# A change to a kernel

A Trainium2 kernel in raw Bass. Each change is traced through the code before it is run; then its result is given, and at the end why.

## The inputs

From the reference program:

~~~python
kernel_name = 'mk_conv_seq_d4_conv_nchw256_r4_f172ab'
~~~

The reference program's inputs, by name, type and shape:

~~~text
x: float32 [8, 64, 16, 16]
L0_conv_Wq: float32 [8, 64]
L0_conv_bq: float32 [8]
L0_conv_Wk: float32 [8, 64]
L0_conv_bk: float32 [8]
L0_conv_Wv: float32 [32, 64]
L0_conv_bv: float32 [32]
L0_conv_Wo: float32 [64, 32]
L0_conv_bo: float32 [64]
L0_conv_gamma: float32 [1]
L1_conv_Wq: float32 [8, 64]
L1_conv_bq: float32 [8]
L1_conv_Wk: float32 [8, 64]
L1_conv_bk: float32 [8]
L1_conv_Wv: float32 [64, 64]
L1_conv_bv: float32 [64]
L2_conv_gamma0: float32 [64]
L2_conv_beta0: float32 [64]
L2_conv_w0: float32 [64, 64, 3, 3]
L2_conv_gamma1: float32 [64]
L2_conv_beta1: float32 [64]
L2_conv_w1: float32 [64, 64, 3, 3]
L3_conv_weight: float32 [4, 4, 16]
L3_conv_bias: float32 [4, 16]
~~~

## The kernel

This version passes the check below. Parts that the changes do not touch are left out, as marked.

~~~python
from contextlib import ExitStack
import concourse.bass as bass
import numpy as np
from concourse import mybir
F32 = mybir.dt.float32
F16 = mybir.dt.float16
BF16 = mybir.dt.bfloat16
U32 = mybir.dt.uint32
ALU = mybir.AluOpType
ACT = mybir.ActivationFunctionType
AX = mybir.AxisListType
P = 128
B, C, H, W = 8, 64, 16, 16
G = 2
PAIRS = B // G
N = H * W
CH = N // P
FREE = PAIRS * N
LAYERS = 2
ITERS = LAYERS * PAIRS
CQ = C // 8
CV = C // 2
PARTS = ((0, 0), (0, 1), (1, 0), (1, 1), (0, 2), (2, 0), (1, 2), (2, 1))
SPLIT = 3
BLOCK = 32
PART_ROWS = (0, 64, 96)
TAPS = 9
WP = W + 2
HALF = 512
Q = 4
CJ = C // Q
NTOT = B * N
BN_EPS = 1e-5
M2 = 2
WARM = (4, 13, 2, 14, 3, 15)
WARM_START = (6, 1, 2, 2)
E_SQUARE_MIN = 1e-37
FP16_ROOM = 128.0
(P_BQK0, P_BQK1, P_GAMMA, P_BO, P_BV0, P_BV1, P_BNG0, P_BNB0, P_BNG1, P_BNB1,
 P_BIAS3) = range(11)
P_W3 = 11
P_COLS = P_W3 + Q * Q
K_ID = 0
K_MH = K_ID + P
K_FIRST = K_MH + 1
K_AVG = K_FIRST
K_DIF = K_AVG + P
K_REP = K_DIF + P
K_ONES = K_REP + P
K_MASKJ = K_ONES + P
K_HOT = K_MASKJ + C
K_EXPO = K_HOT + Q
K_EPSN = K_EXPO + Q
K_OWN = K_EPSN + C
K_COLS = K_OWN + G * P
A_P0, A_V0, A_O0, A_P1, A_V1 = (P * n for n in range(5))
A_COLS = 5 * P
# ... lines 58 to 76 left out
def selectors():
    out = np.zeros((P, 3, P), np.float16)
    out[:, 0] = np.eye(P)
    for g in range(G):
        for n, pair in enumerate(PARTS):
            for o in range(2):
                for ch in range(CQ):
                    row = PART_ROWS[pair[o]] + (o * G + g) * CQ + ch
                    out[row, 1 + o, g * C + n * CQ + ch] = 1.0
    return out
def build(nc, x, attn_w, params, consts, select, conv_w, out):
    with ExitStack() as ctx:
        def sb(name, shape, dt=F32):
            return ctx.enter_context(nc.sbuf_tensor(name, shape, dt))
        def sem(name):
            return ctx.enter_context(nc.semaphore(name))
        xs = [sb(f"x{n}", [P, FREE]) for n in range(LAYERS + 1)]
        aw = sb("aw", [P, A_COLS])
        prm = sb("prm", [P, P_COLS])
        kst = sb("kst", [P, K_COLS])
        half = sb("half", [P, 3, P], F16)
        cw = [sb(f"cw{n}", [P, TAPS, C]) for n in range(2)]
        wv0 = sb("wv0", [P, P])
        const0 = sb("const0", [P, 1])
        gbo = sb("gbo", [P, 1])
        cut = sb("cut", [P, ITERS, N])
        qk = sb("qk", [P, ITERS, 2, N], BF16)
        vt = sb("vt", [P, 2, CH, P])
        negmax = sb("negmax", [P, 2, G * CH])
        total = sb("total", [P, 2, G * CH])
        lntot = sb("lntot", [P, 2, G * CH])
        shift = sb("shift", [P, 2, CH, P])
        shift_t = sb("shift_t", [P, 2, N], BF16)
        ones16 = sb("ones16", [P, P], BF16)
        probs = sb("probs", [P, 2, G, CH, N])
        stats = [sb(f"stats{n}", [P, 6 * k]) for n, k in ((0, PAIRS), (1, PAIRS), (2, 1))]
        mv = [sb(f"mv{n}", [P, 2]) for n in range(3)]
        npre = sb("npre", [P, 1])
        nxm = sb("nxm", [P, 1])
        nscale = sb("nscale", [P, 1])
        rstd = [sb(f"rstd{n}", [P, 1]) for n in range(2)]
# ... lines 118 to 153 left out
        banks = [ctx.enter_context(nc.psum_tensor(f"bank{n}", [P, HALF], F32)) for n in range(8)]
        pb_rep, pb_v, pb_pv = banks[0], banks[1], banks[3]
        pb_rows = pb_v[:, N:2 * N]
        pb_s, pb_t = [banks[n] for n in (2, 4, 5)], banks[6:8]
# ... lines 158 to 166 left out
        R_COL = 8
        pb_bias = banks[4]
        pb_means = banks[2]
        x_in = [sem(f"x_in{n}") for n in range(PAIRS)]
        p0_in, vo0_in, aw1_in = sem("p0_in"), sem("vo0_in"), sem("aw1_in")
        prm_in, id_in, half_in, kst_in = sem("prm_in"), sem("id_in"), sem("half_in"), sem("kst_in")
        cw_in = [sem(f"cw_in{n}") for n in range(2)]
        pads_set = sem("pads_set")
        wv0_mm, wv0_set, const0_set = sem("wv0_mm"), sem("wv0_set"), sem("const0_set")
        gbo_set = sem("gbo_set")
        proj_mm, part0_out = sem("proj_mm"), sem("part0_out")
        part1_out, part2_out = sem("part1_out"), sem("part2_out")
        rep_mm, qk_out = sem("rep_mm"), sem("qk_out")
        v_mm, v_out = sem("v_mm"), sem("v_out")
        s_mm, max_out = sem("s_mm"), sem("max_out")
        total_out, ln_out, shift_out = sem("total_out"), sem("ln_out"), sem("shift_out")
        shift0_out, shift1_out = sem("shift0_out"), sem("shift1_out")
        rows_mm, rows_out = sem("rows_mm"), sem("rows_out")
        shift_set, ones16_set = sem("shift_set"), sem("ones16_set")
        pow2_out = sem("pow2_out")
        t_mm, exp_out = sem("t_mm"), sem("exp_out")
        pv_mm, x_out = sem("pv_mm"), sem("x_out")
        dve_step, w3_set = sem("dve_step"), sem("w3_set")
        sign_out, taps_out = sem("sign_out"), sem("taps_out")
        wabs_out, e_mm = sem("wabs_out"), sem("e_mm")
        bn_v, pivot_set = sem("bn_v"), sem("pivot_set")
# ... lines 193 to 213 left out
        block = ctx.enter_context(nc.Block())
        def x_of(i):
            lay, b = divmod(i, PAIRS)
            return xs[lay][:, b * N:(b + 1) * N]
        def wait_x(eng, i):
            if i < PAIRS:
                eng.wait_ge(x_in[i], 16)
            else:
                eng.wait_ge(x_out, i - PAIRS + 1)
        def mixed(i):
            return pb_pv[:, 0:N] if i < ITERS - 1 else pb_v[:, 0:N]
        def lanes(g):
            return slice(g * C, (g + 1) * C)
        def quarter(q):
            return slice(q * N, (q + 1) * N)
        def proj(i):
            return (banks[7] if i in (1, 3) else pb_pv)[:, N:2 * N]
        def bias_of(i):
            return P_BQK0 if i < PAIRS else P_BQK1
        def tops(t):
            return t.bitcast(BF16)[:, 1::2]
        def shifts_of(i, part):
            return shift[:, i % 2].rearrange("p u (g c) -> p g u c", g=G)[:, :, :, part]
        def shift_tops(i, part):
            view = shift[:, i % 2].bitcast(BF16)
            return view.rearrange("p u (g c) -> p g u c", g=G)[:, :, :, 2 * part + 1]
        def padded(t, rows, q):
            return t[rows, q, 1:H + 1, 1:W + 1]
        def img(ap):
            return ap.rearrange("p (r w) -> p r w", r=H)
        @block.sync
        def _(sp):
            sp.dma_start(xs[0][:, quarter(0)], x[:, quarter(0)]).then_inc(x_in[0], 16)
            sp.dma_start(prm[:], params).then_inc(prm_in, 16)
            sp.dma_start(half[:], select).then_inc(half_in, 16)
            for b in range(2, PAIRS):
                sp.dma_start(xs[0][:, quarter(b)], x[:, quarter(b)]).then_inc(x_in[b], 16)
            sp.dma_start(aw[:, A_P1:], attn_w[:, A_P1:]).then_inc(aw1_in, 16)
            sp.dma_start(kst[:, 0:K_FIRST], consts[:, 0:K_FIRST]).then_inc(id_in, 16)
            for n in range(2):
# ... lines 254 to 258 left out
                sp.dma_start(out[:, 2 * k * N:2 * (k + 1) * N].rearrange("p (a n) -> p a n", a=2),
                             res[:, 2 * k:2 * (k + 1)]).then_inc(stored, 16)
            sp.wait_ge(stored, 16 * 2)
        @block.gpsimd
        def _(pool):
            zeroed = [t[:].rearrange("p b r w -> p (b r w)").bitcast(U32) for t in conv_in[0] + conv_in[1]]
            nc.gpsimd.memset(shift[:], 0.0).then_inc(shift_set, 1)
            nc.gpsimd.memset(ones16[:], 1.0).then_inc(ones16_set, 1)
            for some in zeroed:
                nc.gpsimd.memset(some, 0).then_inc(pads_set, 1)
            def later_parts(i):
                pool.wait_ge(part0_out, i + 1)
                pool.wait_ge(part2_out, i)
                some = cut[PART_ROWS[1]:P, i]
                nc.gpsimd.tensor_tensor(some, some, tops(some), ALU.subtract).then_inc(part1_out, 1)
                pool.wait_ge(part1_out, i + 1)
                some = cut[PART_ROWS[2]:P, i]
                nc.gpsimd.tensor_tensor(some, some, tops(some), ALU.subtract).then_inc(part2_out, 1)
            def shifts(i):
                pool.wait_ge(ln_out, i + 1)
                pool.wait_ge(part2_out, min(i + 3, ITERS))
                if i == 0:
                    pool.wait_ge(shift_set, 1)
                if i >= 2:
                    pool.wait_ge(rows_mm, i - 1)
                nc.gpsimd.tensor_tensor(shifts_of(i, 0), negmax[:, i % 2].rearrange("p (g u) -> p g u", g=G),
                                        lntot[:, i % 2].rearrange("p (g u) -> p g u", g=G),
                                        ALU.subtract).then_inc(shift0_out, 1)
                pool.wait_ge(shift0_out, i + 1)
                nc.gpsimd.tensor_tensor(shifts_of(i, 1), shifts_of(i, 0), shift_tops(i, 0),
                                        ALU.subtract).then_inc(shift1_out, 1)
                pool.wait_ge(shift1_out, i + 1)
                nc.gpsimd.tensor_tensor(shifts_of(i, 2), shifts_of(i, 1), shift_tops(i, 1),
                                        ALU.subtract).then_inc(shift_out, 1)
            pool.wait_ge(pads_set, len(zeroed))
            later_parts(1)
# ... lines 295 to 298 left out
            for i in range(1, ITERS):
# ... lines 300 to 303 left out
                if i == 5:
                    pool.wait_ge(prm_in, 16)
                    pool.wait_ge(x_out, PAIRS)
                    nc.gpsimd.tensor_scalar(base[:], x_of(ITERS - 1), prm[:, P_BV1:P_BV1 + 1], 1.0,
                                            ALU.add, ALU.mult).then_inc(base_out, 1)
                    pool.wait_ge(base_out, 1)
            pool.wait_ge(id_in, 16)
# ... lines 311 to 316 left out
            for n in range(2):
# ... lines 318 to 326 left out
                pool.wait_ge(shift_part, n + 1)
                nc.gpsimd.tensor_tensor(bn_b[n][:], bn_t[n][:, 5:6], bn_b[n][:], ALU.subtract).then_inc(shift0_set, 1)
                pool.wait_ge(shift0_set, n + 1)
                for q in range(1, PAIRS):
# ... lines 331 to 335 left out
                    nc.gpsimd.tensor_tensor(padded(conv_in[n][1], lanes(0), q), img(act32[lanes(1), quarter(q)]),
                                            padded(conv_in[n][1], lanes(1), q), ALU.subtract).then_inc(lo1_out, 1)
            pool.wait_ge(lo1_out, 2 * (PAIRS - 1))
            expo = [kst[:, K_EXPO + q:K_EXPO + q + 1] for q in range(Q)]
# ... lines 340 to 349 left out
        def _(act):
            act.dma_start(aw[:, A_P0:A_V0], attn_w[:, A_P0:A_V0]).then_inc(p0_in, 16)
            act.dma_start(xs[0][:, quarter(1)], x[:, quarter(1)]).then_inc(x_in[1], 16)
            act.dma_start(aw[:, A_V0:A_P1], attn_w[:, A_V0:A_P1]).then_inc(vo0_in, 16)
            nc.scalar.preload_act_table_set("natural_log_exp_and_others")
            act.wait_ge(prm_in, 16)
            def value_weights():
                nc.scalar.activation(gbo[:], prm[:, P_BO:P_BO + 1], ACT.Identity,
                                     scale=prm[:, P_GAMMA:P_GAMMA + 1]).then_inc(gbo_set, 1)
                act.wait_ge(wv0_mm, 1)
                nc.scalar.activation(wv0[:], pb_e[:, 0:P], ACT.Identity,
                                     scale=prm[:, P_GAMMA:P_GAMMA + 1]).then_inc(wv0_set, 1)
                act.wait_ge(gbo_set, 1)
                nc.scalar.activation(const0[:], pb_e[:, P:P + 1], ACT.Identity, scale=prm[:, P_GAMMA:P_GAMMA + 1],
                                     bias=gbo[:]).then_inc(const0_set, 1)
            def sum_exps(i, g, t):
                if i >= 2:
                    act.wait_ge(shift_out, i - 1)
                act.wait_ge(max_out, 2 * i + g + 1)
                n = g * CH + t
                part = pb_s[(2 * i + g) % 3][:, t * N:(t + 1) * N]
                nc.scalar.activation(part, part, ACT.Exp,
                                     bias=negmax[:, i % 2, n:n + 1],
                                     accum_out=total[:, i % 2, n:n + 1]).then_inc(total_out, 1)
            def logs(i):
                act.wait_ge(total_out, 2 * CH * (i + 1))
                nc.scalar.activation(lntot[:, i % 2, :], total[:, i % 2, :], ACT.Ln).then_inc(ln_out, 1)
            def exps(i, g):
                if i >= 2:
                    act.wait_ge(pv_mm, i - 1)
                act.wait_ge(t_mm, 2 * i + g + 1)
                nc.scalar.activation(probs[:, i % 2, g], pb_t[g][:].rearrange("p (t n) -> p t n", t=CH),
                                     ACT.Exp).then_inc(exp_out, 1)
            def shift_rows(i):
                act.wait_ge(rows_mm, i + 1)
                if i >= 2:
                    act.wait_ge(t_mm, 2 * (i - 1))
                nc.scalar.activation(shift_t[:, i % 2, :], pb_rows, ACT.Identity).then_inc(rows_out, 1)
            value_weights()
            for g in range(G):
                for t in range(CH):
                    sum_exps(0, g, t)
            logs(0)
            for i in range(ITERS):
                if i + 1 < ITERS:
                    sum_exps(i + 1, 0, 0)
                    sum_exps(i + 1, 0, 1)
                    sum_exps(i + 1, 1, 0)
                shift_rows(i)
                if i + 1 < ITERS:
                    sum_exps(i + 1, 1, 1)
# ... lines 401 to 409 left out
            act.wait_ge(last_stats, 1)
            nc.scalar.activation(xs[LAYERS][:, quarter(PAIRS - 1)], mixed(ITERS - 1), ACT.Identity).then_inc(x_last, 1)
            act.wait_ge(x_last, 1)
            for n in range(2):
# ... lines 414 to 417 left out
                for g, hi_out in enumerate((hi0_out, hi1_out)):
                    rows = lanes(g)
                    nc.scalar.activation(padded(conv_in[n][g], rows, 0), img(z0[n][rows]), ACT.Relu,
                                         scale=rstd[n][rows], bias=beta[rows]).then_inc(hi_out, 1)
                act.wait_ge(shift0_set, n + 1)
                for q in range(1, PAIRS):
# ... lines 424 to 427 left out
                    nc.scalar.activation(act32[:, quarter(q)], src, ACT.Relu, scale=bn_s[n][:],
                                         bias=bn_b[n][:]).then_inc(act_out, 1)
                    if q >= 2:
                        rows = lanes(1)
                        nc.scalar.activation(padded(conv_in[n][1], rows, q), img(src[rows]), ACT.Relu,
                                             scale=bn_s[n][rows], bias=bn_b[n][rows]).then_inc(hi1_out, 1)
            act.wait_ge(comb_mm, 3)
            act.wait_ge(pivot_set, 2)
            nc.scalar.activation(npre[:], pb_small[:, 0:1], ACT.Identity, scale=nscale[:],
                                 bias=nxm[:]).then_inc(pre_out, 1)
            act.wait_ge(pre_out, 1)
            for q in range(PAIRS):
                nc.scalar.activation(xc[:, quarter(q)], xs[LAYERS][:, quarter(q)], ACT.Identity,
                                     bias=npre[:]).then_inc(xc_out, 1)
            for q in range(PAIRS):
                act.wait_ge(yt_mm, q + 1)
                nc.scalar.activation(yt[:, 2 * q:2 * q + 2],
                                     pb_yt[q % 2][:, 0:2 * P].rearrange("p (k g c) -> p k g c", k=2, g=G),
                                     ACT.Identity).then_inc(yt_out, 1)
            act.wait_ge(sum_mm, 1)
            nc.scalar.activation(dmean[:], pb_bias[:, 0:1], ACT.Identity, scale=-2.0 / NTOT).then_inc(dmean_out, 1)
            act.wait_ge(dmean_out, 1)
            for q in range(2):
                nc.scalar.activation(zc[:, quarter(q)], yc[:, quarter(q)], ACT.Identity,
                                     bias=dmean[:]).then_inc(zc_out, 1)
            act.wait_ge(root_out, 1)
            for n in range(2):
# ... lines 455 to 458 left out
            for q in range(2, PAIRS):
                nc.scalar.activation(zc[:, quarter(q)], yc[:, quarter(q)], ACT.Identity,
                                     bias=dmean[:]).then_inc(zc_out, 1)
            for k in range(0, PAIRS, 2):
                act.wait_ge(fin_mm, k + 1)
                nc.scalar.activation(res[:, k], pb_out[k][:, 0:N], ACT.Identity,
                                     bias=prm[:, P_BIAS3:P_BIAS3 + 1]).then_inc(res_act, 1)
        @block.tensor
        def _(pe):
            mm = nc.tensor.matmul
            ident = kst[:, K_ID:K_ID + P]
            def value_weights():
                pe.wait_ge(vo0_in, 16)
                pe.wait_ge(prm_in, 16)
                mm(pb_e[:, 0:P], aw[0:C, A_V0:A_V0 + P], aw[0:C, A_O0:A_O0 + P], start=True, stop=True)
                mm(pb_e[:, P:P + 1], aw[0:C, A_O0:A_O0 + P], prm[0:C, P_BV0:P_BV0 + 1],
                   start=True, stop=True).then_inc(wv0_mm, 1)
            one = nc.const_aps.tensor(1.0, (P, 1), BF16)
            filler, filled = one.to_broadcast([P, P]), one.to_broadcast([P, HALF])
            def keep_warm(count, bank=pb_warm):
                for _ in range(count):
                    mm(bank[:], filler, filled, start=True, stop=True)
            def project(i):
                wait_x(pe, i)
                if i in (0, PAIRS):
                    pe.wait_ge(p0_in if i == 0 else aw1_in, 16)
                if i >= 2:
                    pe.wait_ge(part0_out, i - 1 if i < PAIRS else i)
                w = A_P0 if i < PAIRS else A_P1
                mm(proj(i), aw[:, w:w + P], x_of(i), start=True, stop=True).then_inc(proj_mm, 1)
            def replicate(i):
                pe.wait_ge(part2_out, i + 1)
                if i == 0:
                    pe.wait_ge(half_in, 16)
                else:
                    pe.wait_ge(qk_out, i)
                for o in range(2):
                    last = mm(pb_rep[:, o * N:(o + 1) * N], half[:, 1 + o, :], tops(cut[:, i]), start=True, stop=True)
                last.then_inc(rep_mm, 1)
            def values(i):
                if i >= PAIRS:
                    wait_x(pe, i)
                if i >= 1:
                    pe.wait_ge(v_out, i)
                    pe.wait_ge(rows_out, i)
                if i == 0:
                    pe.wait_ge(wv0_set, 1)
                wv = wv0[:] if i < PAIRS else aw[:, A_V1:A_V1 + P]
                for t in range(CH):
                    last = mm(pb_v[:, t * P:(t + 1) * P], x_of(i)[:, t * P:(t + 1) * P], wv,
                              start=True, stop=True)
                last.then_inc(v_mm, 1)
            def scores(i):
                pe.wait_ge(qk_out, i + 1)
                for g in range(G):
                    unit = 2 * i + g
                    if unit >= 3:
                        pe.wait_ge(total_out, CH * (unit - 2))
                    if unit == 2:
                        pe.wait_ge(const0_set, 1)
                for t in range(CH):
                    for g in range(G):
                        rows = slice(C * g, C * (g + 1))
                        last = mm(pb_s[(2 * i + g) % 3][:, t * N:(t + 1) * N], qk[rows, i, 0, t * P:(t + 1) * P],
                                  qk[rows, i, 1, :], start=True, stop=True)
                        if t == CH - 1:
                            last.then_inc(s_mm, 1)
            def scores_t(i):
                if i == 0:
                    pe.wait_ge(part0_out, PAIRS)
                    pe.wait_ge(ones16_set, 1)
                else:
                    pe.wait_ge(exp_out, 2 * i)
                for t in range(CH):
                    for g in range(G):
                        rows = slice(C * g, C * (g + 1))
                        mm(pb_t[g][:, t * N:(t + 1) * N], qk[rows, i, 1, t * P:(t + 1) * P],
                           qk[rows, i, 0, :], start=(t == 0), stop=False, skip_group_check=True)
            def add_shifts(i):
                pe.wait_ge(rows_out, i + 1)
                for g in range(G):
                    rows = slice(C * g, C * (g + 1))
                    mm(pb_t[g][:].rearrange("p (t n) -> p t n", t=CH), ones16[rows, :],
                       shift_t[rows, i % 2, :].unsqueeze(1).to_broadcast([C, CH, N]),
                       start=False, stop=True, skip_group_check=True).then_inc(t_mm, 1)
            def shifts_to_rows(i):
                pe.wait_ge(shift_out, i + 1)
                pe.wait_ge(v_out, i + 1)
                tops = shift[:, i % 2].bitcast(BF16)
                for u in range(CH):
                    last = mm(pb_rows[:, u * P:(u + 1) * P], tops[:, u, 1::2], half[:, 0, :], start=True, stop=True)
                last.then_inc(rows_mm, 1)
            def mix(i, g):
                if g == 0:
                    pe.wait_ge(v_out, i + 1)
                    if i < ITERS - 1:
                        pe.wait_ge(part0_out, min(max(i + 4, PAIRS), ITERS))
                        if i >= 1:
                            pe.wait_ge(x_out, i)
# ... lines 558 to 563 left out
                for t in range(CH):
                    last = mm(mixed(i)[g * C:(g + 1) * C], vt[:, i % 2, t, g * C:(g + 1) * C],
                              probs[:, i % 2, g, t, :], start=(t == 0 and i < ITERS - 1), stop=(t == CH - 1),
                              skip_group_check=(i == ITERS - 1))
                if g == 1:
                    last.then_inc(pv_mm, 1)
            def weight_means():
                pe.wait_ge(kst_in, 16)
                pe.wait_ge(wabs_out, 2)
                pe.wait_ge(total_out, 2 * CH * (ITERS - 1))
                for n in range(2):
                    last = mm(pb_mean[:, n:n + 1], kst[:, K_ONES:K_ONES + P], wabs[n][:],
                              start=True, stop=True)
                last.then_inc(e_mm, 1)
            keep_warm(WARM_START[0], pb_t[0])
            project(0)
            project(1)
            keep_warm(WARM_START[1], pb_t[0])
            project(2)
            replicate(0)
            value_weights()
            keep_warm(WARM_START[2], pb_t[0])
            scores(0)
            replicate(1)
            project(3)
            values(0)
            keep_warm(WARM_START[3], pb_t[0])
            scores(1)
            for i in range(ITERS):
                scores_t(i)
                if i + 2 < ITERS:
                    replicate(i + 2)
                if i < ITERS - 1:
                    shifts_to_rows(i)
                if PAIRS <= i + 3 < ITERS:
                    project(i + 3)
                add_shifts(i)
                if i + 2 < ITERS:
                    scores(i + 2)
                if i + 1 < ITERS:
                    values(i + 1)
                if i == ITERS - 2:
                    weight_means()
# ... lines 607 to 609 left out
                mix(i, 1)
            def combine(n, some):
                for g in range(G):
                    last = mm(pb_small[:, (PAIRS * g + some.start) * 6:(PAIRS * g + some.stop) * 6],
                              kst[:, K_OWN + g * P:K_OWN + (g + 1) * P],
                              stats[n][:, some.start * 6:some.stop * 6], start=True, stop=True)
                if some.stop == PAIRS:
                    last.then_inc(comb_mm, 1)
            def conv_taps(n, q, some):
                for k in some:
                    dy, dx = divmod(k, 3)
                    for g in range(G):
                        last = mm(img(pb_conv[n][q][lanes(g), 0:N]), taps[n][:, k, :],
                                  conv_in[n][g][:, q, dy:dy + H, dx:dx + W],
                                  start=(k == 0), stop=(k == TAPS - 1))
                if k == TAPS - 1:
                    last.then_inc(conv_mm, 1)
            def inputs_ready(n, q):
                pe.wait_ge(lo0_out, n * PAIRS + q + 1)
                if q == 0:
                    pe.wait_ge(lo1_first, n + 1)
                else:
                    pe.wait_ge(lo1_out, n * (PAIRS - 1) + q)
            def conv(n, q):
                inputs_ready(n, q)
                conv_taps(n, q, range(TAPS))
            def transposed(q):
                pe.wait_ge(yc_out, q + 1)
                if q >= 2:
                    pe.wait_ge(yt_out, q - 1)
                for k in range(2):
                    col = (2 * q + k) * P
                    last = nc.tensor.transpose(pb_yt[q % 2][:, k * P:(k + 1) * P], yc[:, col:col + P], ident)
                last.then_inc(yt_mm, 1)
            def gram(q):
                pe.wait_ge(yt_out, q + 1)
                for k in range(2 * q, 2 * q + 2):
                    for g in range(G):
                        last = mm(pb_gram[lanes(g), 0:C], yt[:, k, g, 0:C], yt[:, k, g, :],
                                  start=(g == 1 and k == 0), stop=(k == FREE // P - 1), skip_group_check=True)
                if q == PAIRS - 1:
                    last.then_inc(gram_mm, 1)
            pe.wait_ge(x_out, ITERS - 1)
            pe.wait_ge(stats0_out, PAIRS - 1)
# ... lines 654 to 670 left out
            pe.wait_ge(bn_v, 1)
            mm(pb_small[:, 0:1], kst[:, K_AVG:K_AVG + P], mv[2][:, 0:1], start=True, stop=True).then_inc(comb_mm, 1)
            conv(1, 2)
            mm(pb_gram[lanes(0), 0:C], kst[0:C, K_ID:K_ID + C], kst[0:C, K_EPSN:K_EPSN + C],
# ... lines 675 to 687 left out
            pe.wait_ge(sum_out, 1)
            mm(pb_means[:, 0:Q], kst[:, K_REP:K_REP + P], sum_q[:], start=True, stop=True).then_inc(means_mm, 1)
            mm(pb_bias[:, 0:1], kst[:, K_AVG:K_AVG + P], sum_all[:], start=True, stop=True).then_inc(sum_mm, 1)
            pe.wait_ge(cov_out, 1)
            mm(pb_small[:, R_COL:R_COL + Q * Q], kst[:, K_REP:K_REP + P],
               cov_q[:].rearrange("p i r -> p (i r)"), start=True, stop=True).then_inc(cov_mm, 1)
            keep_warm(WARM[5])
            pe.wait_ge(fw_out, 1)
            weights = final_w[:].rearrange("p q j -> p (q j)")
            for k in range(0, PAIRS, 2):
                pe.wait_ge(zc_out, k + 2)
                for g in range(G):
                    for half_out in range(2):
                        last = mm(pb_out[k + g][lanes(half_out), 0:N], weights[lanes(g)],
                                  zc[lanes(g), quarter(k + half_out)], start=True, stop=True)
                    last.then_inc(fin_mm, 1)
        @block.vector
        def _(dve):
            ve = nc.vector
            steps = [0]
            def step(ins):
                ins.then_inc(dve_step, 1)
                steps[0] += 1
                dve.wait_ge(dve_step, steps[0])
            dve.wait_ge(prm_in, 16)
            def power_of_two(n):
                t, col = bn_t[n], (P_BNG0, P_BNG1)[n]
                step(ve.tensor_reduce(t[:, 0:1], prm[:, col:col + 2], AX.X, ALU.max, apply_absolute_value=True))
                step(ve.tensor_scalar(t[:, 1:2], t[:, 0:1], 1e-30, 1.0 / FP16_ROOM, ALU.max, ALU.mult))
                step(ve.tensor_scalar(t[:, 2:3].bitcast(U32), t[:, 1:2].bitcast(U32), 0x7F800000, None,
                                      ALU.bitwise_and))
                ve.reciprocal(t[:, 3:4], t[:, 2:3]).then_inc(pow2_out, 1)
                dve.wait_ge(pow2_out, n + 1)
                step(ve.tensor_scalar(t[:, 4:6], prm[:, col:col + 2], t[:, 3:4], None, ALU.mult))
            def weight_sum(n):
                dve.wait_ge(cw_in[n], 16)
                ve.tensor_reduce(wabs[n][:], cw[n][:], AX.XY, ALU.add,
                                 apply_absolute_value=True).then_inc(wabs_out, 1)
            def maxima(i, g):
                if i >= 2:
                    dve.wait_ge(shift_out, i - 1)
                dve.wait_ge(s_mm, 2 * i + g + 1)
                ve.tensor_reduce(negmax[:, i % 2, g * CH:(g + 1) * CH],
                                 pb_s[(2 * i + g) % 3][:].rearrange("p (t n) -> p t n", t=CH),
                                 AX.X, ALU.max, negate=True).then_inc(max_out, 1)
            def first_parts(i):
                dve.wait_ge(proj_mm, i + 1)
                bias = bias_of(i)
                ve.tensor_scalar(cut[:, i], proj(i), prm[:, bias:bias + 1], None, ALU.add).then_inc(part0_out, 1)
            def later_parts(i):
                dve.wait_ge(part0_out, i + 1)
                some = cut[PART_ROWS[1]:P, i]
                ve.tensor_tensor(some, some, tops(some), ALU.subtract).then_inc(part1_out, 1)
                dve.wait_ge(part1_out, i + 1)
                some = cut[PART_ROWS[2]:P, i]
                ve.tensor_tensor(some, some, tops(some), ALU.subtract).then_inc(part2_out, 1)
            def queries_keys(i):
                dve.wait_ge(rep_mm, i + 1)
                ve.tensor_copy(qk[:, i].rearrange("p o n -> p (o n)"), pb_rep[:]).then_inc(qk_out, 1)
            def values_out(i):
                dve.wait_ge(v_mm, i + 1)
                if i >= 2:
                    dve.wait_ge(pv_mm, i - 1)
                ve.tensor_copy(vt[:, i % 2],
                               pb_v[:, 0:CH * P].rearrange("p (t c) -> p t c", t=CH)).then_inc(v_out, 1)
            def add_shortcut(i):
                lay, b = divmod(i, PAIRS)
                dve.wait_ge(pv_mm, i + 1)
                if i == 0:
                    dve.wait_ge(const0_set, 1)
                const = const0[:] if lay == 0 else prm[:, P_BV1:P_BV1 + 1]
                cols = slice(b * N, (b + 1) * N)
                ve.scalar_tensor_tensor(xs[lay + 1][:, cols], mixed(i), const, xs[lay][:, cols],
                                        ALU.add, ALU.add).then_inc(x_out, 1)
            def statistics(b):
                dve.wait_ge(x_out, ITERS - PAIRS + b + 1)
                some = stats[0][:, 6 * b:6 * b + 6]
                ve.bn_stats(some, xs[LAYERS][:, b * N:(b + 1) * N]).then_inc(stats0_out if b else stats0_raw, 1)
                if b == 0:
                    dve.wait_ge(stats0_raw, 1)
                    ve.tensor_scalar(some[:, M2:M2 + 1], some[:, M2:M2 + 1], BN_EPS * PAIRS * N, None,
                                     ALU.add).then_inc(stats0_out, 1)
            first_parts(0)
            later_parts(0)
            first_parts(1)
            queries_keys(0)
            first_parts(2)
            maxima(0, 0)
            maxima(0, 1)
            queries_keys(1)
            first_parts(3)
            maxima(1, 0)
            maxima(1, 1)
            values_out(0)
            for i in range(ITERS):
                if i >= 1:
                    add_shortcut(i - 1)
                if i + 2 < ITERS:
                    queries_keys(i + 2)
                if i == 0:
                    power_of_two(0)
                if PAIRS <= i + 3 < ITERS:
# ... lines 790 to 801 left out
            ve.tensor_copy(tt[:, :, Q:2 * Q],
                           prm[:, P_W3:P_W3 + Q * Q].rearrange("p (i r) -> p i r", i=Q)).then_inc(w3_set, 1)
            dve.wait_ge(pv_mm, ITERS)
            ve.bn_stats(stats[0][:, 6 * 3:], mixed(ITERS - 1)).then_inc(last_stats, 1)
            dve.wait_ge(last_stats, 1)
            dve.wait_ge(kst_in, 16)
            def first_inputs(n):
                if n == 1:
                    dve.wait_ge(lo1_first, 1)
                step(ve.tensor_scalar(act32[:, quarter(0)], z0[n][:], rstd[n][:], bn_t[n][:, 5:6],
                                      ALU.mult, ALU.add))
                for g, (hi_out, lo_out) in enumerate(((hi0_out, lo0_out), (hi1_out, lo1_first))):
                    dve.wait_ge(hi_out, n * (PAIRS, PAIRS - 1)[g] + 1)
                    ve.scalar_tensor_tensor(padded(conv_in[n][g], lanes(1 - g), 0),
                                            img(act32[lanes(g), quarter(0)]), 0.0,
                                            padded(conv_in[n][g], lanes(g), 0),
                                            ALU.max, ALU.subtract).then_inc(lo_out, 1)
            def high_parts(n, q):
                dve.wait_ge(act_out, n * (PAIRS - 1) + q)
                if q == 1:
                    ve.tensor_copy(padded(conv_in[n][1], lanes(1), q),
                                   img(act32[lanes(1), quarter(q)])).then_inc(hi1_dve, 1)
                ve.tensor_copy(padded(conv_in[n][0], lanes(0), q),
                               img(act32[lanes(0), quarter(q)])).then_inc(hi0_out, 1)
            def low_part(n, q):
                dve.wait_ge(hi0_out, n * PAIRS + q + 1)
                ve.tensor_tensor(padded(conv_in[n][0], lanes(1), q), img(act32[lanes(0), quarter(q)]),
                                 padded(conv_in[n][0], lanes(0), q), ALU.subtract).then_inc(lo0_out, 1)
            def conv0_statistics(q):
                dve.wait_ge(conv_mm, q + 1)
                ve.bn_stats(stats[1][:, 6 * q:6 * q + 6], pb_conv[0][q][:, 0:N]).then_inc(stats_out, 1)
            for n in range(2):
# ... lines 834 to 850 left out
                if n == 0:
# ... lines 852 to 860 left out
                    ve.tensor_tensor(stats[1][:, M2:M2 + 1], stats[1][:, M2:M2 + 1], eps1[:],
                                     ALU.add).then_inc(eps1_set, 1)
                    conv0_statistics(1)
                    ve.tensor_scalar(nscale[:], emean[:, 1:2], -1.0, None, ALU.mult).then_inc(pivot_set, 1)
                    ve.tensor_scalar(nxm[:], mv[0][:, 0:1], -1.0, None, ALU.mult).then_inc(pivot_set, 1)
                    conv0_statistics(2)
                    conv0_statistics(3)
# ... lines 868 to 882 left out
            step(ve.tensor_reduce(sum_all[:], sums[:], AX.X, ALU.add))
            ve.tensor_scalar(sum_q[:], hot, sum_all[:], None, ALU.mult).then_inc(sum_out, 1)
            dve.wait_ge(gram_mm, 1)
            step(ve.tensor_tensor(gmask[:].rearrange("p q j -> p (q j)"), pb_gram[:, 0:C],
# ... lines 887 to 899 left out
            def products(j):
                left, cols = Q - 1 - j, 2 * Q - 1 - j
                row = tt[:, j:j + 1, j + 1:].to_broadcast([P, left, cols])
                lij = tt[:, j, j + 1:Q].unsqueeze(2).to_broadcast([P, left, cols])
                return tt[:, j + 1:, j + 1:], upd[:, j + 1:, j + 1:], row, lij
            below, some, row, lij = products(0)
            step(ve.tensor_tensor(some, row, lij, ALU.mult))
            ve.scalar_tensor_tensor(below, below, tt[:, 0, 0:1], some,
                                    ALU.mult, ALU.subtract).then_inc(pivot_out, 1)
            for j in range(1, Q - 1):
                below, some, row, lij = products(j)
                dve.wait_ge(pivot_out, j)
                step(ve.reciprocal(inv[:, j:j + 1], tt[:, j, j:j + 1]))
                step(ve.scalar_tensor_tensor(some, row, inv[:, j:j + 1], lij, ALU.mult, ALU.mult))
                ve.tensor_tensor(below, below, some, ALU.subtract).then_inc(pivot_out, 1)
            dve.wait_ge(pivot_out, Q - 1)
            dve.wait_ge(hot_out, 2)
# ... lines 917 to 924 left out
            for k in range(1, PAIRS, 2):
                dve.wait_ge(fin_mm, k + 1)
                ve.tensor_scalar(res[:, k], pb_out[k][:, 0:N], prm[:, P_BIAS3:P_BIAS3 + 1], None,
                                 ALU.add).then_inc(res_dve, 1)
def kernel(**inputs):
    import concourse.bacc as bacc
    from concourse.bass_utils import run_bass_kernel_spmd
    a = {name: np.asarray(v) for name, v in inputs.items()}
    def halves(m):
        return np.concatenate([m, m], axis=0)
    def diagonal(m, rows=C):
        out = np.zeros((P, P), m.dtype)
        out[0:m.shape[0], 0:m.shape[1]] = m
        out[rows:rows + m.shape[0], C:C + m.shape[1]] = m
        return out
    x = a["x"].reshape(G, PAIRS, C, N).transpose(0, 2, 1, 3).reshape(P, FREE)
    def projection(wq, wk):
        out = np.zeros((P, P // BLOCK, 2, G, CQ), wq.dtype)
        for g in range(G):
            rows = slice(g * C, (g + 1) * C)
            out[rows, :, 0, g] = wq.T[:, None, :]
            out[rows, :, 1, g] = wk.T[:, None, :]
        return out.reshape(P, P)
    attn_w = np.concatenate([
        projection(a["L0_conv_Wq"], a["L0_conv_Wk"]),
        diagonal(a["L0_conv_Wv"], CV), diagonal(a["L0_conv_Wo"].T, CV),
        projection(a["L1_conv_Wq"], a["L1_conv_Wk"]),
        diagonal(a["L1_conv_Wv"].T)], axis=1)
    params = np.zeros((P, P_COLS), np.float32)
    for lay, col in enumerate((P_BQK0, P_BQK1)):
        both = np.concatenate([a[f"L{lay}_conv_b{o}"] for o in "qqkk"])
        params[:, col] = np.concatenate([both] * (P // BLOCK))
    for g in range(G):
        params[g * CV:(g + 1) * CV, P_BV0] = a["L0_conv_bv"]
    params[:, P_GAMMA] = a["L0_conv_gamma"][0]
    for col, name in ((P_BO, "L0_conv_bo"), (P_BV1, "L1_conv_bv"), (P_BNG0, "L2_conv_gamma0"),
                      (P_BNB0, "L2_conv_beta0"), (P_BNG1, "L2_conv_gamma1"), (P_BNB1, "L2_conv_beta1")):
        params[:, col] = halves(a[name])
    params[:, P_BIAS3] = halves(a["L3_conv_bias"].reshape(C))
    w3 = a["L3_conv_weight"].transpose(2, 1, 0).reshape(CJ, Q * Q)
    params[:, P_W3:P_W3 + Q * Q] = np.concatenate([w3] * (G * Q), axis=0)
    conv_w = [halves(a[f"L2_conv_w{n}"].reshape(C, C, TAPS).transpose(1, 2, 0).reshape(C, TAPS * C))
              for n in range(2)]
    nc = bacc.Bacc("TRN2", target_bir_lowering=False, num_devices=1)
    arrays = {"x_in": x, "attn_w": attn_w, "params": params, "consts": constants(),
              "select": selectors().reshape(P, 3 * P),
              "conv_w0": conv_w[0], "conv_w1": conv_w[1]}
    arrays = {name: np.ascontiguousarray(v) for name, v in arrays.items()}
    t = {name: nc.dram_tensor(name, v.shape, mybir.dt.from_np(v.dtype), kind="ExternalInput").ap()
         for name, v in arrays.items()}
    out = nc.dram_tensor("out", (P, FREE), F32, kind="ExternalOutput").ap()
# ... lines 976 to 982 left out
~~~

## The check

Each version is built for the chip and then run in the instruction-level simulator with its race detector on. The run must end, and the outputs must be finite and agree with the reference within bounds. A version can fail by a data race, a semaphore race, a deadlock, NaN or inf, wrong values, a read of memory that it has not written, or a refusal by the build. The simulator fills memory that was never written with NaN and refuses most reads of bytes that still belong to an earlier tile. The race detector takes semaphore waits and drains, with what follows from them, as order. Queue order serves between TensorE's matmuls and transposes, except in the row-tile case below; on another engine it does not order a compute instruction's write after an earlier compute instruction's read, whatever the distance. It also counts as data races, when nothing orders them, two engines on one PSUM bank and 32-partition quadrant, reads included; two matmuls from different row tiles of one tiling mode into one bank and quadrant; and two Pool instructions in which different Q7 cores both read or both write the same 16 partitions, the cores being counted from each operand's start partition. A wait on an engine's compute instruction covers its earlier compute instructions. Most reads of SBUF or PSUM bytes last written under another tensor's name are refused, padding included.

## Change 1, to the kernel above

~~~diff
--- before.py
+++ after.py
@@ -33,12 +33,12 @@
 BN_EPS = 1e-5
 M2 = 2
 WARM = (4, 13, 2, 14, 3, 15)
-WARM_START = (6, 1, 2, 2)
+WARM_START = (6, 1)
 E_SQUARE_MIN = 1e-37
 FP16_ROOM = 128.0
 (P_BQK0, P_BQK1, P_GAMMA, P_BO, P_BV0, P_BV1, P_BNG0, P_BNB0, P_BNG1, P_BNB1,
- P_BIAS3) = range(11)
-P_W3 = 11
+ P_BIAS3, P_BK_FIRST) = range(12)
+P_W3 = 12
 P_COLS = P_W3 + Q * Q
 K_ID = 0
 K_MH = K_ID + P
@@ -102,6 +102,7 @@
         cut = sb("cut", [P, ITERS, N])
         qk = sb("qk", [P, ITERS, 2, N], BF16)
         vt = sb("vt", [P, 2, CH, P])
+        first = sb("first", [G * BLOCK, 2, N])
         negmax = sb("negmax", [P, 2, G * CH])
         total = sb("total", [P, 2, G * CH])
         lntot = sb("lntot", [P, 2, G * CH])
@@ -177,6 +178,7 @@
         proj_mm, part0_out = sem("proj_mm"), sem("part0_out")
         part1_out, part2_out = sem("part1_out"), sem("part2_out")
         rep_mm, qk_out = sem("rep_mm"), sem("qk_out")
+        first_k_mm, first_k_out = sem("first_k_mm"), sem("first_k_out")
         v_mm, v_out = sem("v_mm"), sem("v_out")
         s_mm, max_out = sem("s_mm"), sem("max_out")
         total_out, ln_out, shift_out = sem("total_out"), sem("ln_out"), sem("shift_out")
@@ -268,15 +270,16 @@
                 nc.gpsimd.memset(some, 0).then_inc(pads_set, 1)
             def later_parts(i):
                 pool.wait_ge(part0_out, i + 1)
-                pool.wait_ge(part2_out, i)
+                if i >= 2:
+                    pool.wait_ge(part2_out, i - 1)
                 some = cut[PART_ROWS[1]:P, i]
                 nc.gpsimd.tensor_tensor(some, some, tops(some), ALU.subtract).then_inc(part1_out, 1)
-                pool.wait_ge(part1_out, i + 1)
+                pool.wait_ge(part1_out, i)
                 some = cut[PART_ROWS[2]:P, i]
                 nc.gpsimd.tensor_tensor(some, some, tops(some), ALU.subtract).then_inc(part2_out, 1)
             def shifts(i):
                 pool.wait_ge(ln_out, i + 1)
-                pool.wait_ge(part2_out, min(i + 3, ITERS))
+                pool.wait_ge(part2_out, min(i + 2, ITERS - 1))
                 if i == 0:
                     pool.wait_ge(shift_set, 1)
                 if i >= 2:
@@ -385,6 +388,9 @@
                 if i >= 2:
                     act.wait_ge(t_mm, 2 * (i - 1))
                 nc.scalar.activation(shift_t[:, i % 2, :], pb_rows, ACT.Identity).then_inc(rows_out, 1)
+            act.wait_ge(first_k_mm, 1)
+            nc.scalar.activation(first[:, 1], pb_rep[0:G * BLOCK, 0:N], ACT.Identity,
+                                 bias=prm[0:G * BLOCK, P_BK_FIRST:P_BK_FIRST + 1]).then_inc(first_k_out, 1)
             value_weights()
             for g in range(G):
                 for t in range(CH):
@@ -486,12 +492,19 @@
                     pe.wait_ge(part0_out, i - 1 if i < PAIRS else i)
                 w = A_P0 if i < PAIRS else A_P1
                 mm(proj(i), aw[:, w:w + P], x_of(i), start=True, stop=True).then_inc(proj_mm, 1)
+            def project_first():
+                wait_x(pe, 0)
+                pe.wait_ge(p0_in, 16)
+                for n, (bank, done) in enumerate(((proj(0), proj_mm), (pb_rep[:, 0:N], first_k_mm))):
+                    cols = n * G * CQ
+                    mm(bank[0:G * BLOCK], aw[:, A_P0 + cols:A_P0 + cols + G * BLOCK], x_of(0), start=True, stop=True).then_inc(done, 1)
             def replicate(i):
-                pe.wait_ge(part2_out, i + 1)
-                if i == 0:
+                pe.wait_ge(part2_out, i)
+                if i == 1:
                     pe.wait_ge(half_in, 16)
+                    pe.wait_ge(first_k_out, 1)
                 else:
-                    pe.wait_ge(qk_out, i)
+                    pe.wait_ge(qk_out, i - 1)
                 for o in range(2):
                     last = mm(pb_rep[:, o * N:(o + 1) * N], half[:, 1 + o, :], tops(cut[:, i]), start=True, stop=True)
                 last.then_inc(rep_mm, 1)
@@ -508,8 +521,18 @@
                     last = mm(pb_v[:, t * P:(t + 1) * P], x_of(i)[:, t * P:(t + 1) * P], wv,
                               start=True, stop=True)
                 last.then_inc(v_mm, 1)
+            def operands(i, g):
+                if i == 0:
+                    rows = slice(BLOCK * g, BLOCK * g + CQ)
+                    return first[rows, 0], first[rows, 1]
+                rows = slice(C * g, C * (g + 1))
+                return qk[rows, i, 0], qk[rows, i, 1]
             def scores(i):
-                pe.wait_ge(qk_out, i + 1)
+                if i == 0:
+                    pe.wait_ge(part0_out, 1)
+                    pe.wait_ge(first_k_out, 1)
+                else:
+                    pe.wait_ge(qk_out, i)
                 for g in range(G):
                     unit = 2 * i + g
                     if unit >= 3:
@@ -518,9 +541,9 @@
                         pe.wait_ge(const0_set, 1)
                 for t in range(CH):
                     for g in range(G):
-                        rows = slice(C * g, C * (g + 1))
-                        last = mm(pb_s[(2 * i + g) % 3][:, t * N:(t + 1) * N], qk[rows, i, 0, t * P:(t + 1) * P],
-                                  qk[rows, i, 1, :], start=True, stop=True)
+                        queries, keys = operands(i, g)
+                        last = mm(pb_s[(2 * i + g) % 3][:, t * N:(t + 1) * N], queries[:, t * P:(t + 1) * P],
+                                  keys, start=True, stop=True)
                         if t == CH - 1:
                             last.then_inc(s_mm, 1)
             def scores_t(i):
@@ -531,9 +554,9 @@
                     pe.wait_ge(exp_out, 2 * i)
                 for t in range(CH):
                     for g in range(G):
-                        rows = slice(C * g, C * (g + 1))
-                        mm(pb_t[g][:, t * N:(t + 1) * N], qk[rows, i, 1, t * P:(t + 1) * P],
-                           qk[rows, i, 0, :], start=(t == 0), stop=False, skip_group_check=True)
+                        queries, keys = operands(i, g)
+                        mm(pb_t[g][:, t * N:(t + 1) * N], keys[:, t * P:(t + 1) * P],
+                           queries, start=(t == 0), stop=False, skip_group_check=True)
             def add_shifts(i):
                 pe.wait_ge(rows_out, i + 1)
                 for g in range(G):
@@ -576,22 +599,21 @@
                               start=True, stop=True)
                 last.then_inc(e_mm, 1)
             keep_warm(WARM_START[0], pb_t[0])
-            project(0)
+            project_first()
             project(1)
-            keep_warm(WARM_START[1], pb_t[0])
+            scores(0)
+            value_weights()
             project(2)
-            replicate(0)
-            value_weights()
-            keep_warm(WARM_START[2], pb_t[0])
-            scores(0)
             replicate(1)
             project(3)
+            keep_warm(WARM_START[1], pb_t[0])
+            scores(1)
             values(0)
-            keep_warm(WARM_START[3], pb_t[0])
-            scores(1)
             for i in range(ITERS):
+                if i == 0:
+                    replicate(2)
                 scores_t(i)
-                if i + 2 < ITERS:
+                if 0 < i < ITERS - 2:
                     replicate(i + 2)
                 if i < ITERS - 1:
                     shifts_to_rows(i)
@@ -732,15 +754,13 @@
                                  AX.X, ALU.max, negate=True).then_inc(max_out, 1)
             def first_parts(i):
                 dve.wait_ge(proj_mm, i + 1)
+                if i == 0:
+                    ve.tensor_scalar(first[:, 0], proj(0)[0:G * BLOCK],
+                                     prm[0:G * BLOCK, P_BQK0:P_BQK0 + 1], None,
+                                     ALU.add).then_inc(part0_out, 1)
+                    return
                 bias = bias_of(i)
                 ve.tensor_scalar(cut[:, i], proj(i), prm[:, bias:bias + 1], None, ALU.add).then_inc(part0_out, 1)
-            def later_parts(i):
-                dve.wait_ge(part0_out, i + 1)
-                some = cut[PART_ROWS[1]:P, i]
-                ve.tensor_tensor(some, some, tops(some), ALU.subtract).then_inc(part1_out, 1)
-                dve.wait_ge(part1_out, i + 1)
-                some = cut[PART_ROWS[2]:P, i]
-                ve.tensor_tensor(some, some, tops(some), ALU.subtract).then_inc(part2_out, 1)
             def queries_keys(i):
                 dve.wait_ge(rep_mm, i + 1)
                 ve.tensor_copy(qk[:, i].rearrange("p o n -> p (o n)"), pb_rep[:]).then_inc(qk_out, 1)
@@ -768,12 +788,10 @@
                     ve.tensor_scalar(some[:, M2:M2 + 1], some[:, M2:M2 + 1], BN_EPS * PAIRS * N, None,
                                      ALU.add).then_inc(stats0_out, 1)
             first_parts(0)
-            later_parts(0)
             first_parts(1)
-            queries_keys(0)
-            first_parts(2)
             maxima(0, 0)
             maxima(0, 1)
+            first_parts(2)
             queries_keys(1)
             first_parts(3)
             maxima(1, 0)
@@ -942,8 +960,10 @@
         out = np.zeros((P, P // BLOCK, 2, G, CQ), wq.dtype)
         for g in range(G):
             rows = slice(g * C, (g + 1) * C)
-            out[rows, :, 0, g] = wq.T[:, None, :]
-            out[rows, :, 1, g] = wk.T[:, None, :]
+            for block in range(P // BLOCK):
+                place = 1 - g if block == 1 else g
+                out[rows, block, 0, place] = wq.T
+                out[rows, block, 1, place] = wk.T
         return out.reshape(P, P)
     attn_w = np.concatenate([
         projection(a["L0_conv_Wq"], a["L0_conv_Wk"]),
@@ -956,6 +976,7 @@
         params[:, col] = np.concatenate([both] * (P // BLOCK))
     for g in range(G):
         params[g * CV:(g + 1) * CV, P_BV0] = a["L0_conv_bv"]
+    params[0:G * BLOCK, P_BK_FIRST] = params[G * CQ:G * CQ + G * BLOCK, P_BQK0]
     params[:, P_GAMMA] = a["L0_conv_gamma"][0]
     for col, name in ((P_BO, "L0_conv_bo"), (P_BV1, "L1_conv_bv"), (P_BNG0, "L2_conv_gamma0"),
                       (P_BNB0, "L2_conv_beta0"), (P_BNG1, "L2_conv_gamma1"), (P_BNB1, "L2_conv_beta1")):
~~~

### Trace

1. Hunks, in the diff's order.
- `WARM_START` shrinks to two entries. `P_BK_FIRST` = 11 is added, `P_W3` becomes 12, and `P_COLS` becomes 28.
- New SBUF tensor `first`, [64, 2, 256] F32.
- New semaphores `first_k_mm` and `first_k_out`.
- Pool `later_parts` and `shifts`: the counts on `part1_out` and `part2_out` drop by one.
- ACT: one new activation, `pb_rep[0:64, 0:N]` into `first[:, 1]`, ahead of `value_weights`.
- PE `project_first`: two matmuls, into `proj(0)` (bank 3) and `pb_rep` (bank 0).
- PE `replicate`: waits become `part2_out` i, and `first_k_out` or `qk_out` i-1.
- PE `operands`, `scores`, `scores_t`: item 0 reads `first`; the `qk_out` wait becomes i.
- PE prologue: `project(0)` and `replicate(0)` go, the order changes, and `replicate(2)` moves ahead of `scores_t(0)`.
- DVE: `first_parts(0)` writes `first[:, 0]`. `later_parts` is deleted, with its call for 0, and the call `queries_keys(0)` goes.
- Host: block 1 of the projection swaps its two places, and the `P_BK_FIRST` column is filled.

2. Do the constants hold? There are eleven names plus one, against `range(12)`. `P_W3 = 12` follows the last index, and the host fills `params[:, P_W3:P_W3 + Q * Q]` by name. The column count closes.

3. Do the `project_first` columns give the right rows? A block holds 32 columns: q at two places of 8, then k at two places of 8. With `place = 1 - g if block == 1 else g`, columns 0-7 are q of g0 and 32-39 are q of g1. For n = 0, columns 0:64 put q g0 on rows 0-7 and q g1 on rows 32-39. For n = 1, `cols` = 16, so columns 16:80 put 16-23 (k g0) on rows 0-7 and 48-55 (k g1) on rows 32-39. `operands(0, g)` reads rows `BLOCK * g` to `BLOCK * g + CQ`, which are those rows. The bias `params[16:80, P_BQK0]` gives bk on both. `selectors` uses rows from 0, 64 and 96 only, so the swapped block 1 is not picked up elsewhere. The values are right.

4. Who writes `first` before it is read? DVE writes `first[:, 0]` after `proj_mm` 1, with `prm_in` waited on before. ACT writes `first[:, 1]` after `first_k_mm` 1, also behind its `prm_in` wait. `scores(0)` waits on `part0_out` 1 and `first_k_out` 1. Both halves cover 64 partitions, so rows 32-39 are written. `scores_t(0)` comes later on the same queue. This closes.

5. Are the operands legal, and do row tiles clash? Both operands of a group start at partition 0 or 32. The Trainium skill's TensorE page allows row slices at 32i. In `scores(0)`, g0 writes bank 2 and g1 bank 4, one row tile per bank. In `scores_t(0)`, g0 writes bank 6 and g1 bank 7. `add_shifts(0)` then writes bank 7 from rows 64-127, but it waits on `rows_out` 1. ACT posts that after `rows_mm` 1, which follows `scores_t(0)` on PE. That is ordered.

6. Are banks 0 and 3 free for their next writers? `project(2)` rewrites the bank 3 half after `part0_out` 1. `replicate(1)` writes bank 0 after `first_k_out` 1, and its DVE-side order of bank 0 then depends on `qk_out`. `first_parts(2)` still waits on `proj_mm` 3, and the count is kept: `project_first` posts 1, `project(1)` 2, `project(2)` 3. Nothing is unordered here.

7. Do the Pool counts agree with the loss of item 0's parts? `later_parts(1)` is now the first source of `part1_out` and `part2_out`. It waits on `part0_out` 2, posts `part1_out` 1, waits on `part1_out` for i = 1, and posts `part2_out` 1. `later_parts(2)` waits on `part2_out` 1 and on `part1_out` 2. `shifts(0)` waits on 2 (items 1 and 2), and the last `shifts` on 7, the total. `replicate(1)` waits on `part2_out` 1. The Pool calls between lines 295 and 303 are partly left out, but these counts are consistent.

8. `replicate(0)` also posted `rep_mm`; was that semaphore's reader moved too? The sole printed increment is `last.then_inc(rep_mm, 1)` inside `replicate`. The reader is an unchanged context line in the diff: `dve.wait_ge(rep_mm, i + 1)` in `queries_keys`. The first call on DVE is now `queries_keys(1)`, which waits for `rep_mm` 2. On PE `replicate(1)` is the first call and brings `rep_mm` to 1 only.

9. Can the second increment come anyway? PE order after `replicate(1)` is `project(3)`, one warm matmul, `scores(1)`, `values(0)`, then in the loop `replicate(2)`. `project(3)` needs `part0_out` 2, which is met. `scores(1)` executes `pe.wait_ge(qk_out, i)` with i = 1. The only poster of `qk_out` is the `tensor_copy` in `queries_keys`, so it stands at 0. DVE order up to there is `first_parts(0)`, `first_parts(1)`, `maxima(0, 0)`, `maxima(0, 1)`, `first_parts(2)`, `queries_keys(1)`, and it stops at that wait.

So PE waits for `qk_out` 1 at `scores(1)`, and DVE waits for `rep_mm` 2, which only `replicate(2)` behind `scores(1)` could post. Even at `replicate(2)` itself the line `pe.wait_ge(qk_out, i - 1)` asks for 1. The cycle is closed twice over.

10. Does everything before the stop run? ACT posts `first_k_out`, passes `value_weights` once `wv0_mm` is posted after `scores(0)`, and does the four `sum_exps(0, ...)` and `logs(0)`. Then `sum_exps(1, 0, 0)` waits on `max_out` 3, which needs the stuck DVE. Pool's `later_parts(1)` depends on `part0_out` 2, posted before the stop. Steps 4 to 7 show no race on that stretch. The omitted lines of PE's `mix` and its loop tail, and the later DVE lines, lie behind the stop.

11. A middle and a last trip, for completeness: `queries_keys(4)` would want `rep_mm` 5 where `replicate(4)` brings 4, and `queries_keys(7)` wants 8 where only seven calls exist. The shift by one is uniform, so it is a missed decrement: `part1_out`, `part2_out` and `qk_out` were all lowered and `rep_mm` was not.

12. Weighing: data layout, biases, Pool counts and bank ordering close. The `rep_mm` wait fails on every schedule and is met in the prologue, before any output exists. The forecast is that the run stops with PE at `scores(1)` and DVE at `queries_keys(1)`.

Verdict before the run: it deadlocks (chance of passing: 2 in 100).

### Result

The version deadlocked.

~~~text
DeadlockException: Deadlock detected!
simulate(): machine quiescent with 28 timeline(s) still parked — deadlock:
  core 0 I-1113: parked on SemWait { wait: SyncWait { sync_type: semaphore, id: 122, ant_name: Some("rep_mm"), wait_mode: sem_ge_imm, wait_value: Some(2), wait_reg: None }, receive_overhead_ns: 7 }
  core 0 I-267: parked on SemWait { wait: SyncWait { sync_type: semaphore, id: 129, ant_name: Some("max_out"), wait_mode: sem_ge_imm, wait_value: Some(3), wait_reg: None }, receive_overhead_ns: 8 }
[cut]
~~~

## Trying a fix

Steps 8 and 9 already found this. I-1113 parked on `rep_mm` for 2 is `queries_keys(1)`; I-267 parked on `max_out` for 3 is `sum_exps(1, 0, 0)`. With seven `replicate` calls numbered from 1, item `i` has to be awaited with count `i`.

~~~diff
--- before.py
+++ after.py
@@ -763,5 +763,5 @@
                 ve.tensor_scalar(cut[:, i], proj(i), prm[:, bias:bias + 1], None, ALU.add).then_inc(part0_out, 1)
             def queries_keys(i):
-                dve.wait_ge(rep_mm, i + 1)
+                dve.wait_ge(rep_mm, i)
                 ve.tensor_copy(qk[:, i].rearrange("p o n -> p (o n)"), pb_rep[:]).then_inc(qk_out, 1)
             def values_out(i):
~~~

`replicate(1)` brings `rep_mm` to 1, so `queries_keys(1)` runs and posts the `qk_out` 1 that `scores(1)` and `replicate(2)` need. Item 7 waits for 7, the total. The count still names the right matmul, so `pb_rep` is not read early. The remaining risk is a left-out line that waits for the old total of `qk_out`, `rep_mm` or `part2_out`; the printed counts agree with one another, so a pass is likely. Chance of passing: 88 in 100.

The patched version passed the check.

The run confirms that the hang is gone and no second fault showed in the simulator; the patched version was not run on a chip. The patch cures the fault: each copy out of `pb_rep` still waits for its own item's matmuls, with no order added and no part of the change given up. The left-out lines that the forecast named as a risk did not stop it. The printed lines show no other place to mend.

## Why change 1 failed

The deciding rule comes from the code: a wait can only be met by increments that are not queued behind it. Before the change `replicate(0)` posted the first `rep_mm`, so i + 1 was exactly the count that item i's own call brought.

A chip would hang too (not run): the Trainium skill's hang page names unsatisfiable semaphore waits as a cause of hangs.

The trace in hindsight. The forecast was right. Steps 8 and 9 decided it, and they hold.

The patched version, differing in that one wait, settles the doubts on `first`, the swapped places, the row tiles and the lowered Pool counts, as far as the simulator goes. Step 7 noted that the Pool calls are partly left out; the verdict did not rest on them.

To carry over. When a change drops the first call of a routine that increments a semaphore once per item, recount every wait on that semaphore, including waits in unchanged lines on another engine, against the calls that remain.
